# A change to a kernel

A Trainium2 kernel in Tile. Each change is traced through the code before it is run; then its result is given, and at the end why.

## The inputs

From the reference program:

~~~python
kernel_name = 'mk_macaron_d1_jaxref_r8_0ca6c4'
~~~

The reference program's inputs, by name, type and shape:

~~~text
L0_attn_x: float32 [8, 512, 128]
L0_attn_Wq: float32 [128, 128]
L0_attn_bq: float32 [128]
L0_attn_Wk: float32 [128, 128]
L0_attn_bk: float32 [128]
L0_attn_Wv: float32 [128, 128]
L0_attn_bv: float32 [128]
L0_attn_gamma: float32 [128]
L0_attn_beta: float32 [128]
L0_ffn_ln_gamma: float32 [128]
L0_ffn_ln_beta: float32 [128]
L0_ffn_router_w: float32 [8, 128]
L0_ffn_gate_up_w: float32 [8, 768, 128]
L0_ffn_down_w: float32 [8, 128, 384]
L0_ffn_shared_gate_up_w: float32 [256, 128]
L0_ffn_shared_down_w: float32 [128, 128]
~~~

## The kernel

This version passes the check below. Parts that the changes do not touch are left out, as marked.

~~~python
from contextlib import ExitStack
import concourse.bass as bass
import concourse.tile as tile
from concourse import mybir
from concourse.masks import make_identity
from concourse._compat import with_exitstack
F32 = mybir.dt.float32
F16 = mybir.dt.float16
U32 = mybir.dt.uint32
I32 = mybir.dt.int32
AF = mybir.ActivationFunctionType
ALU = mybir.AluOpType
AX = mybir.AxisListType
P = 128
H = 128
NB = 8
W = 4
NE = 8
NF = 3
FF = NF * P
EW = 3 * FF
TOPK = 32
EPS = 1e-5
NEG_SLOPE = 0.01
TINY = 2.0**-126
TAKEN = -3.0e38
NG = 2
GB = NB // NG
GW = GB * W
GT = GW * P
NT = 2 * GT // P + NE - 1
NTP = (NT + 3) // 4 * 4
# ... lines 33 to 39 stand in the diff
@with_exitstack
def kernel_body(
    ctx: ExitStack,
    tc: tile.TileContext,
    x: bass.AP,
    wqkvT: bass.AP,
    bqk: bass.AP,
    bv: bass.AP,
    attn_gamma: bass.AP,
    attn_beta: bass.AP,
    ffn_gb: bass.AP,
    router_wT: bass.AP,
    expert_w: bass.AP,
    sh_gate_upT: bass.AP,
    sh_downT: bass.AP,
    out: bass.AP,
):
    nc = tc.nc
    x_t = x.rearrange("b (w p) h -> b p w h", p=P)
    out_t = out.rearrange("b (w p) h -> b p w h", p=P)
    const = ctx.enter_context(tc.tile_pool(name="const", bufs=1))
    wts = ctx.enter_context(tc.tile_pool(name="wts", bufs=1))
    xpool = ctx.enter_context(tc.tile_pool(name="xpool", bufs=NB))
    grp = ctx.enter_context(tc.tile_pool(name="grp", bufs=2))
    one = ctx.enter_context(tc.tile_pool(name="one", bufs=1))
    front = ctx.enter_context(tc.tile_pool(name="front", bufs=GB))
    attn = ctx.enter_context(tc.tile_pool(name="attn", bufs=GB))
    work = ctx.enter_context(tc.tile_pool(name="work", bufs=2))
    small = ctx.enter_context(tc.tile_pool(name="small", bufs=2 * GB))
    hid = ctx.enter_context(tc.tile_pool(name="hid", bufs=3))
    gat = ctx.enter_context(tc.tile_pool(name="gat", bufs=4))
    ps_gu = ctx.enter_context(tc.tile_pool(name="ps_gu", bufs=3, space=bass.MemoryType.PSUM))
    ps_t = ctx.enter_context(tc.tile_pool(name="ps_t", bufs=1, space=bass.MemoryType.PSUM))
    ps_y = ctx.enter_context(tc.tile_pool(name="ps_y", bufs=1, space=bass.MemoryType.PSUM))
    ps_m = ctx.enter_context(tc.tile_pool(name="ps_m", bufs=3, space=bass.MemoryType.PSUM))
    dram = ctx.enter_context(tc.tile_pool(name="dram", bufs=1, space=bass.MemoryType.DRAM))
    xs = [xpool.tile([P, W, H], F32, tag="x", name=f"x_{b}") for b in range(NB)]
    for b in range(GB):
        nc.sync.dma_start(xs[b], x_t[b])
    gb = const.tile([P, 2], F32, tag="gb", name="gb")
    nc.sync.dma_start(gb, ffn_gb)
    rwT = const.tile([P, NE], F32, tag="rwT", name="rwT")
    nc.sync.dma_start(rwT, router_wT)
    gus = wts.tile([P, 2, P], F32, tag="gus", name="gu_sh")
# ... lines 84 to 89 stand in the diff
    bv_sb = const.tile([P, 1, H], F32, tag="bv", name="bv_sb")
# ... lines 91 to 98 stand in the diff
        nc.sync.dma_start(bqk_sb, bqk)
        nc.sync.dma_start(bv_sb[:, 0, :], bv.to_broadcast([P, H]))
        nc.sync.dma_start(ga_sb[:, 0, :], attn_gamma.to_broadcast([P, H]))
        nc.sync.dma_start(be_sb[:, 0, :], attn_beta.to_broadcast([P, H]))
    ident = const.tile([P, P], F32, tag="ident", name="ident")
    make_identity(nc, ident)
    mhalf = const.tile([P, GW], F32, tag="mhalf", name="mhalf")
    nc.gpsimd.memset(mhalf, -0.5)
    ones = const.tile([P, P], F32, tag="ones", name="ones")
    nc.gpsimd.memset(ones, 1.0)
    before = const.tile([P, P], F32, tag="before", name="before")
    nc.gpsimd.memset(before, 1.0)
    nc.gpsimd.affine_select(
        before, before, [[1, P]], ALU.is_gt, 0.0, base=0, channel_multiplier=-1
    )
    tri = const.tile([P, NE, NE], F32, tag="tri", name="tri")
    nc.gpsimd.memset(tri, 1.0)
    nc.gpsimd.affine_select(
        tri, tri, [[1, NE], [-1, NE]], ALU.is_ge, 0.0, base=0, channel_multiplier=0
    )
    zero = const.tile([1, H], F32, tag="zero", name="zero")
    nc.gpsimd.memset(zero, 0.0)
    def iota(name, shape, pattern, base=0, channel_multiplier=0, dtype=F32):
        t = const.tile(shape, dtype, tag=name, name=name)
        nc.gpsimd.iota(
            t, pattern, base=base, channel_multiplier=channel_multiplier,
            allow_small_or_imprecise_dtypes=True,
        )
        return t
    rev8 = iota("rev8", [P, 1, NE], [[0, 1], [-1, NE]], base=NE)
    lane = iota("lane", [P, 1, P], [[0, 1], [1, P]])
    tno = iota("tno", [P, 1, NTP], [[0, 1], [1, NTP]])
    fills = iota("fills", [P, 1, GW], [[0, 1], [P, GW]])
    toks = const.tile([P, 2, GW, 1], F16, tag="toks", name="toks")
    for k in range(2):
        sign = 1 - 2 * k
        nc.gpsimd.iota(
            toks[:, k], [[sign * P, GW], [0, 1]], base=sign, channel_multiplier=sign,
# ... lines 137 to 139 left out
    PAD = GW // 2
    csum = []
    for i in range(2):
        t = const.tile([P, PAD + GW, NE], F32, tag=f"cs{i}", name=f"csum_{i}")
        nc.gpsimd.memset(t[:, 0:PAD, :], 0.0)
        csum.append(t)
    def stats(src, name):
        st = small.tile([P, W, 6], F32, tag="st", name=f"st{name}")
        mv = small.tile([P, W, 2], F32, tag="mv", name=f"mv{name}")
        for w in range(W):
            nc.vector.bn_stats(st[:, w, :], src[:, w, :])
        for w in range(W):
            nc.vector.bn_aggr(mv[:, w, :], st[:, w, :])
        return mv
    def scales(mv, name, factor=1.0, eps=EPS):
        ve = small.tile([P, W], F32, tag="ve", name=f"ve{name}")
        nc.gpsimd.tensor_scalar(ve, mv[:, :, 1], factor, eps, ALU.mult, ALU.add)
        rstd = small.tile([P, W], F32, tag="rstd", name=f"rstd{name}")
        nc.gpsimd.tensor_tensor(rstd, ve, mhalf[:, 0:W], ALU.pow)
        return rstd
    def shifts(mv, rstd, name):
        nb = small.tile([P, W], F32, tag="nb", name=f"nb{name}")
        nc.vector.scalar_tensor_tensor(nb, mv[:, :, 0], -1.0, rstd, ALU.mult, ALU.mult)
        return nb
    def normalize(dst, src, mv, rstd):
        for w in range(W):
            nc.vector.tensor_scalar(
                dst[:, w, :], src[:, w, :], mv[:, w, 0:1], rstd[:, w : w + 1],
                ALU.subtract, ALU.mult,
            )
    def normalize_act(dst, src, rstd, nb):
        for w in range(W):
            nc.scalar.activation(
                dst[:, w, :], src[:, w, :], AF.Identity,
                bias=nb[:, w : w + 1], scale=rstd[:, w : w + 1],
            )
    def transposed(src, name, n=W):
        tp = ps_m.tile([P, W, P], F32, tag="m", name=name)
        for w in range(n):
            nc.tensor.transpose(tp[:, w, :], src[:, w, :], ident)
        return tp
    routed = {}
    class Routing:
        pass
    def begin(key, g):
        r = routed[key, g] = Routing()
        r.rows = dram.tile([1 + GT, H], F32, tag=f"n{key}{g}", name=f"rows_{key}_{g}")
        r.ys = dram.tile([1 + 2 * GT + NTP * P, H], F32, tag=f"y{key}{g}", name=f"ys_{key}_{g}")
# ... lines 188 to 194 stand in the diff
        nm = f"_{key}_{b}"
        mv = stats(xb, nm)
# ... lines 197 to 211 stand in the diff
        for w in range(W):
            nc.tensor.matmul(lg[:, w, 0:NE], nT[:, w, :], rwT, start=True, stop=True)
# ... lines 214 to 219 stand in the diff
        pg = ps_m.tile([P, W, P], F32, tag="m", name=f"pgs_{key}_{b}")
        nc.tensor.matmul(pg, gus[:, 0, :], nT, start=True, stop=True)
        yield 0.6
        s = work.tile([P, W, P], F32, tag="ss", name=f"ss_{key}_{b}")
        nc.scalar.activation(s, pg, AF.Silu)
        pu = ps_m.tile([P, W, P], F32, tag="m", name=f"pus_{key}_{b}")
        nc.tensor.matmul(pu, gus[:, 1, :], nT, start=True, stop=True)
        yield 0.6
        nc.vector.tensor_tensor(s, pu, s, ALU.mult)
        yield 0.7
        ysh = ps_m.tile([P, W, H], F32, tag="m", name=f"ysh_{key}_{b}")
        for w in range(W):
            nc.tensor.matmul(ysh[:, w, :], s[:, w, :], dns, start=True, stop=True)
        yield 0.6
        nc.vector.tensor_tensor(xb, ysh, xb, ALU.add)
        yield 0.7
    def route(key, g):
        r = routed[key, g]
        lgs = r.lgs
        full = [P, GW, NE]
        def big(tag):
            return one.tile(full, F32, tag=tag, name=f"{tag}_{key}_{g}")
        def col(tag):
            return one.tile([P, GW, 1], F32, tag=tag, name=f"{tag}_{key}_{g}")
        mx, sm, m0, m1, i0 = (col(t) for t in ("mx", "sm", "m0", "m1", "i0"))
        pr, eq, o0, o1 = (big(t) for t in ("pr", "eq", "o0", "o1"))
        nc.vector.tensor_reduce(mx[:, :, 0], lgs, AX.X, ALU.max)
        yield 0.32
        nc.vector.tensor_tensor(pr, lgs, mx.to_broadcast(full), ALU.subtract)
        yield 0.32
        nc.scalar.activation(pr, pr, AF.Exp)
        nc.vector.tensor_reduce(sm[:, :, 0], pr, AX.X, ALU.add)
        yield 0.32
        nc.vector.reciprocal(sm, sm)
        yield 0.32
        nc.vector.tensor_tensor(pr, pr, sm.to_broadcast(full), ALU.mult)
        yield 0.32
        nc.vector.scalar_tensor_tensor(pr, pr, TINY, pr, ALU.is_ge, ALU.mult)
        yield 0.32
        def first(o, m):
            nc.vector.tensor_reduce(m[:, :, 0], pr, AX.X, ALU.max)
            yield 0.32
            nc.vector.tensor_tensor(eq, pr, m.to_broadcast(full), ALU.is_equal)
            yield 0.32
            nc.vector.tensor_tensor(eq, eq, rev8.to_broadcast(full), ALU.mult)
            yield 0.32
            nc.vector.tensor_reduce(i0[:, :, 0], eq, AX.X, ALU.max)
            yield 0.32
            nc.vector.tensor_tensor(
                o, rev8.to_broadcast(full), i0.to_broadcast(full), ALU.is_equal
            )
            yield 0.32
        yield from first(o0, m0)
# ... lines 273 to 278 stand in the diff
        yield 0.32
        nc.vector.tensor_copy(a[:, PAD:, :], own)
        yield 0.32
        step = 1
        while step < GW:
            nc.vector.tensor_tensor(
                c[:, PAD:, :], a[:, PAD:, :], a[:, PAD - step : PAD + GW - step, :], ALU.add
            )
            yield 0.32
            a, c = c, a
            step *= 2
        yield 1.0
        rank = ps_m.tile([P, W, P], F32, tag="m", name=f"rank_{key}_{g}")
        rank = rank.rearrange("p a b -> p (a b)")[:, 0 : (GW + 1) * NE]
# ... lines 293 to 298 stand in the diff
        nc.vector.tensor_copy(cnt[:, :, 0], rank[:, GW, :])
        yield 0.2
        nc.vector.tensor_tensor(
            cmp, cnt.to_broadcast([P, NE, GW]), fills.to_broadcast([P, NE, GW]), ALU.is_gt
        )
        yield 0.32
        tiles = one.tile([P, 1, NE], F32, tag="tiles", name=f"tiles_{key}_{g}")
        nc.vector.tensor_reduce(tiles[:, 0, :], cmp, AX.X, ALU.add)
        yield 0.32
        upto = one.tile([P, NE, NE], F32, tag="upto", name=f"upto_{key}_{g}")
        nc.vector.tensor_tensor(upto, tri, tiles.to_broadcast([P, NE, NE]), ALU.mult)
        yield 0.32
        end = one.tile([P, 1, NE], F32, tag="end", name=f"end_{key}_{g}")
        nc.vector.tensor_reduce(end[:, 0, :], upto, AX.X, ALU.add)
        yield 0.32
        base = one.tile([P, 1, NE], F32, tag="base", name=f"base_{key}_{g}")
        nc.vector.tensor_tensor(base, end, tiles, ALU.subtract)
        yield 0.2
        nc.vector.tensor_scalar(base, base, float(P), None, ALU.mult)
        yield 0.2
        at = big("at")
        nc.vector.tensor_tensor(at, rank[:, 0:GW, :], base.to_broadcast(full), ALU.add)
        yield 0.2
        posf = one.tile([P, 2, GW], F32, tag="posf", name=f"posf_{key}_{g}")
        for k, o in ((0, o0), (1, o1)):
            nc.vector.tensor_tensor(eq, o, at, ALU.mult)
            yield 0.32
            nc.vector.tensor_reduce(posf[:, k, :], eq, AX.X, ALU.add)
            yield 0.32
        pos = one.tile([P, 2 * GW, 1], U32, tag="pos", name=f"pos_{key}_{g}")
        nc.vector.tensor_copy(pos[:, :, 0], posf.rearrange("p k w -> p (k w)"))
        yield 0.2
        lo = one.tile([P, 2 * GW, 1], U32, tag="lo", name=f"lo_{key}_{g}")
        nc.vector.tensor_scalar(lo, pos, P - 1, None, ALU.bitwise_and)
        yield 0.32
        hi = one.tile([P, 2 * GW, 1], U32, tag="hi", name=f"hi_{key}_{g}")
        nc.vector.tensor_scalar(hi, pos, 7, None, ALU.logical_shift_right)
        yield 0.32
        hot = one.tile([P, 2 * GW, NTP], F16, tag="hot", name=f"hot_{key}_{g}")
        nc.vector.tensor_tensor(
            hot, tno.to_broadcast([P, 2 * GW, NTP]), hi.to_broadcast([P, 2 * GW, NTP]),
            ALU.is_equal,
        )
        yield 1.5
        for k in range(2):
            h = hot[:, k * GW : (k + 1) * GW, :]
            nc.vector.tensor_tensor(h, h, toks[:, k].to_broadcast([P, GW, NTP]), ALU.mult)
            yield 0.8
        inv = ps_m.tile([P, W, P], F32, tag="m", name=f"inv_{key}_{g}")
# ... lines 348 to 354 stand in the diff
            )
            all_lanes.append(lanes)
            yield 1.2
        yield 1.0
        for q, lanes in zip(range(0, 2 * GW, part), all_lanes):
            for j in range(part):
                i = q + j
                nc.tensor.matmul(
                    inv, lanes[:, j, :], hot[:, i, :], start=(i == 0), stop=(i == 2 * GW - 1)
                )
        r.src = grp.tile([P, NTP], U32, tag="src", name=f"src_{key}_{g}")
        signed = one.tile([P, NTP], F32, tag="signed", name=f"signed_{key}_{g}")
        nc.vector.tensor_copy(signed, inv)
        yield 0.2
        nc.vector.scalar_tensor_tensor(r.src, signed, -1.0, signed, ALU.mult, ALU.max)
        yield 0.2
        whose = one.tile([P, NTP, NE], F32, tag="whose", name=f"whose_{key}_{g}")
        nc.vector.tensor_tensor(
            whose, end.to_broadcast([P, NTP, NE]),
            tno.rearrange("p o t -> p t o").to_broadcast([P, NTP, NE]), ALU.is_le,
        )
        yield 0.5
        ex = one.tile([P, NTP], F32, tag="ex", name=f"ex_{key}_{g}")
        nc.vector.tensor_reduce(ex, whose, AX.X, ALU.add)
        yield 0.5
        r.off = grp.tile([P, NTP], I32, tag="off", name=f"off_{key}_{g}")
        nc.vector.tensor_scalar(r.off, ex, float(NE - 1), float(EW), ALU.min, ALU.mult)
        yield 0.32
        second = one.tile([P, NTP], F32, tag="second", name=f"second_{key}_{g}")
        nc.vector.tensor_scalar(second, signed, 0.0, float(GT), ALU.is_lt, ALU.mult)
        yield 0.2
        r.dst = grp.tile([P, NTP], U32, tag="dst", name=f"dst_{key}_{g}")
        nc.vector.tensor_tensor(second, second, r.src, ALU.add)
        yield 0.2
        nobody = one.tile([P, NTP], F32, tag="nobody", name=f"nobody_{key}_{g}")
        nc.vector.scalar_tensor_tensor(nobody, signed, 0.0, spare, ALU.is_equal, ALU.mult)
# ... lines 391 to 415 stand in the diff
                self.got[c][:, j, :], None, self.r.rows,
# ... lines 417 to 438 stand in the diff
            pu = ps_gu.tile([P, FF], F32, tag="gu", name=f"pu_{self.nm}_{t}")
            nc.tensor.matmul(pu, xT, ew[:, bass.ds(o + FF, FF)], start=True, stop=True)
            s = hid.tile([P, NF, P], F32, tag="s", name=f"s_{self.nm}_{t}")
            nc.scalar.activation(s.rearrange("p f t -> p (f t)"), pg, AF.Silu)
            self.hs[t], self.ps[t] = s, pu
        def mult(self, t):
            sf = self.hs[t].rearrange("p f t -> p (f t)")
            nc.vector.tensor_tensor(sf, self.ps.pop(t), sf, ALU.mult)
        def flip(self, t):
            s = self.hs[t]
            tp = ps_t.tile([P, NF, P], F32, tag="t", name=f"hTp_{self.nm}_{t}")
            for f in range(NF):
                nc.tensor.transpose(tp[:, f, :], s[:, f, :], ident)
            hT = hid.tile([P, NF, P], F32, tag="hT", name=f"hT_{self.nm}_{t}")
            nc.scalar.copy(hT, tp)
# ... lines 454 to 460 stand in the diff
                nc.tensor.matmul(
# ... lines 462 to 480 stand in the diff
    def load(key, b):
        g, i = divmod(b, GB)
        r = routed[key, g]
        yg = r.yg[b] = gat.tile([P, 2, W, H], F32, tag="yg", name=f"yg_{key}_{b}")
        ys_t = r.ys[1 : 1 + 2 * GT, :].rearrange("(k b w p) h -> b k p w h", k=2, p=P, w=W)
        for k in range(2):
            nc.sync.dma_start(yg[:, k], ys_t[i, k])
    def combine(key, b):
        g, i = divmod(b, GB)
        r = routed[key, g]
        xb = xs[b]
        yg = r.yg[b]
        for w in range(W):
            for k in range(2):
                q = i * W + w
                nc.vector.scalar_tensor_tensor(
                    xb[:, w, :], yg[:, k, w, :], r.gates[:, k, q : q + 1], xb[:, w, :],
                    ALU.mult, ALU.add,
                )
            if w % 2:
                yield 1.4
    def attention(b):
        xb = xs[b]
        h = attn.tile([P, W, H], F32, tag="h", name=f"ha_{b}")
        mv = stats(xb, f"_a_{b}")
        yield 1.3
        rstd = scales(mv, f"_a_{b}")
        yield 0.2
        normalize_act(h, xb, rstd, shifts(mv, rstd, f"_a_{b}"))
        nc.gpsimd.tensor_tensor(xb, xb, be_sb.to_broadcast([P, W, H]), ALU.add)
        yield 0.5
        tp = transposed(h, f"hTp_{b}")
        yield 0.3
        hT = attn.tile([P, W, P], F32, tag="a0", name=f"haT_{b}")
        nc.scalar.copy(hT, tp)
        yield 0.3
        qkT, pqk = [], []
        for i, s in enumerate("qk"):
            pq = ps_m.tile([P, W, P], F32, tag="m", name=f"p{s}_{b}")
            nc.tensor.matmul(pq, wqkv[:, i, :], hT, start=True, stop=True)
            yield 0.4
            t = attn.tile([P, W, P], F32, tag=f"a{i + 1}", name=f"{s}T_{b}")
            nc.scalar.activation(t, pq, AF.Identity, bias=bqk_sb[:, i : i + 1])
            qkT.append(t)
        pv = ps_m.tile([P, W, H], F32, tag="m", name=f"pv_{b}")
        for w in range(W):
            nc.tensor.matmul(pv[:, w, :], hT[:, w, :], wqkv[:, 2, :], start=True, stop=True)
# ... lines 528 to 537 stand in the diff
        tk = attn.tile([P, W, P], F32, tag="a0", name=f"tk_{b}")
        src = sc
        for r in range(TOPK // 8):
            m8 = small.tile([P, W, 8], F32, tag="am8", name=f"am8_{b}_{r}")
            for w in range(W):
                nc.vector.max(m8[:, w, :], src[:, w, :])
            if r == 0:
                nm = small.tile([P, W], F32, tag="nm", name=f"nm_{b}")
                nc.vector.tensor_scalar(nm, m8[:, :, 0], -1.0, None, ALU.mult)
            yield 0.9
            for w in range(W):
                nc.vector.match_replace(tk[:, w, :], m8[:, w, :], src[:, w, :], TAKEN)
            src = tk
            yield 1.1
            if r == 0:
                for w in range(W):
                    nc.scalar.activation(
                        sc[:, w, :], sc[:, w, :], AF.Exp, bias=nm[:, w : w + 1]
# ... lines 556 to 566 stand in the diff
        po = ps_m.tile([P, W, H], F32, tag="m", name=f"po_{b}")
        for w in range(W):
            nc.tensor.matmul(po[:, w, :], pT[:, w, :], v[:, w, :], start=True, stop=True)
        yield 0.4
        o = attn.tile([P, W, H], F32, tag="a2", name=f"o_{b}")
        for w in range(W):
            nc.scalar.activation(o[:, w, :], po[:, w, :], AF.Copy, scale=rs[:, w, :])
        yield 0.4
        nc.vector.scalar_tensor_tensor(o, o, NEG_SLOPE, o, ALU.mult, ALU.max)
        yield 0.7
        nc.gpsimd.tensor_tensor(o, o, h, ALU.add)
        yield 0.3
        mv = stats(o, f"_o_{b}")
        yield 1.3
        rstd = scales(mv, f"_o_{b}")
        yield 0.2
        normalize_act(o, o, rstd, shifts(mv, rstd, f"_o_{b}"))
        yield 0.4
        nc.gpsimd.tensor_tensor(o, o, ga_sb.to_broadcast([P, W, H]), ALU.mult)
        yield 0.3
        nc.vector.tensor_tensor(xb, xb, o, ALU.add)
        yield 0.7
    def chain(*gens):
        for g in gens:
            yield from g
    def together(gens, lag=0, least=0.0):
        live, n = dict(enumerate(gens)), 0
        while live:
            spent = 0.0
            for i in list(live):
                if n >= i * lag:
                    try:
                        cost = next(live[i])
                    except StopIteration:
                        del live[i]
                        continue
                    spent += cost
                    yield cost
            n += 1
            if live and spent < least:
                yield least - spent
    class Beside:
        def __init__(self):
            self.gens, self.credit = [], 0.0
        def add(self, gen):
            self.gens.append(gen)
        def step(self):
            while self.gens:
                try:
                    return next(self.gens[0])
                except StopIteration:
                    self.gens.pop(0)
            return None
        def spend(self, us):
            self.credit += us
            while self.credit > 0:
                cost = self.step()
                if cost is None:
                    self.credit = 0.0
                    return
                self.credit -= cost
        def drain(self, until=lambda: False):
            while not until() and self.step() is not None:
                pass
            self.credit = 0.0
    def blocks(g):
        return range(g * GB, (g + 1) * GB)
    beside = Beside()
    def attend(g):
# ... lines 636 to 642 stand in the diff
        yield from route(1, g)
# ... lines 644 to 746 stand in the diff
    from concourse.bass_utils import run_bass_kernel_spmd
    a = {k: np.asarray(v) for k, v in inputs.items()}
    down = a["L0_ffn_down_w"].transpose(0, 2, 1).reshape(NE, NF, P, H).transpose(0, 2, 1, 3)
    arrays = {
        "x": a["L0_attn_x"],
        "wqkvT": np.stack([a["L0_attn_Wq"].T, a["L0_attn_Wk"].T, a["L0_attn_Wv"].T]),
        "bqk": np.stack([a["L0_attn_bq"], a["L0_attn_bk"]], axis=1),
        "bv": a["L0_attn_bv"][None],
        "attn_gamma": a["L0_attn_gamma"][None],
        "attn_beta": a["L0_attn_beta"][None],
        "ffn_gb": np.stack([a["L0_ffn_ln_gamma"], a["L0_ffn_ln_beta"]], axis=1),
        "router_wT": a["L0_ffn_router_w"].T,
        "expert_w": np.concatenate(
            [a["L0_ffn_gate_up_w"].transpose(0, 2, 1), down.reshape(NE, P, NF * H)], axis=2
        ),
        "sh_gate_upT": a["L0_ffn_shared_gate_up_w"].T,
        "sh_downT": a["L0_ffn_shared_down_w"].T,
    }
    arrays = {f"in_{k}": np.ascontiguousarray(v) for k, v in arrays.items()}
    nc = bacc.Bacc("TRN2", target_bir_lowering=False, num_devices=1)
    args = [
        nc.dram_tensor(k, v.shape, mybir.dt.from_np(v.dtype), kind="ExternalInput").ap()
        for k, v in arrays.items()
    ]
    out = nc.dram_tensor("out_x", a["L0_attn_x"].shape, F32, kind="ExternalOutput").ap()
    with tile.TileContext(nc) as tc:
        kernel_body(tc, *args, out)
    r = run_bass_kernel_spmd(nc, [arrays], core_ids=[0])
    return r.results[0]["out_x"]
~~~

## The check

Each version is built for the chip and then run in the instruction-level simulator with its race detector on. The run must end, and the outputs must be finite and agree with the reference within bounds. A version can fail by a data race, a semaphore race, a deadlock, NaN or inf, wrong values, a read of memory that it has not written, or a refusal by the build. The simulator fills memory that was never written with NaN and refuses most reads of bytes that still belong to an earlier tile. Tile gives a tile its slot at its first write; tiles of one tag take their slots in the order in which the code first writes them, while other ready work may be reordered; a deadlock over slots is found when the kernel is built.

## Change 1, to the kernel above

~~~diff
--- before.py
+++ after.py
@@ -33,7 +33,8 @@
 CH = 4
 LAG = 4
 LEAST = 1.5
-HEAD = 0.3
+HEAD = 1.5
+LANDING = 12.0
 AHEAD = 12
 LAST = 5
 BUDGET = (2.5, 4.2, 4.2, 2.5)
@@ -84,6 +85,8 @@
     nc.sync.dma_start(gus, sh_gate_upT.rearrange("h (c f) -> h c f", f=P))
     dns = wts.tile([P, H], F32, tag="dns", name="dn_sh")
     nc.sync.dma_start(dns, sh_downT)
+    for b in range(GB, NB):
+        nc.sync.dma_start(xs[b], x_t[b])
     ew = wts.tile([P, NE * EW], F32, tag="ew", name="ew")
     wqkv = const.tile([P, 3, H], F32, tag="wqkv", name="wqkv")
     bqk_sb = const.tile([P, 2], F32, tag="bqk", name="bqk_sb")
@@ -91,8 +94,6 @@
     ga_sb = const.tile([P, 1, H], F32, tag="ga", name="ga_sb")
     be_sb = const.tile([P, 1, H], F32, tag="be", name="be_sb")
     def load_rest():
-        for b in range(GB, NB):
-            nc.sync.dma_start(xs[b], x_t[b])
         for e in range(NE):
             nc.sync.dma_start(ew[:, e * EW : (e + 1) * EW], expert_w[e])
         nc.sync.dma_start(wqkv, wqkvT.rearrange("t h o -> h t o"))
@@ -188,7 +189,7 @@
         nc.sync.dma_start(r.rows[0:1, :], zero)
         r.lgs = grp.tile([P, GW, NE], F32, tag="lgs", name=f"lgs_{key}_{g}")
         r.nT, r.yg = {}, {}
-    def norm(key, b):
+    def norm(key, b, on_act=True):
         g, i = divmod(b, GB)
         r = routed[key, g]
         xb = xs[b]
@@ -197,15 +198,17 @@
         yield 1.3
         rstd = scales(mv, nm, 1.0 + EPS, EPS * EPS)
         yield 0.2
-        nb = shifts(mv, rstd, nm)
         n = front.tile([P, W, H], F32, tag="n1", name=f"n1_{key}_{b}")
-        normalize_act(n, xb, rstd, nb)
+        if on_act:
+            normalize_act(n, xb, rstd, shifts(mv, rstd, nm))
+        else:
+            normalize(n, xb, mv, rstd)
         rows_t = r.rows[1 : 1 + GT, :].rearrange("(b w p) h -> b p w h", p=P, w=W)
         nc.sync.dma_start(rows_t[i], n)
-        yield 1.0
+        yield 1.6
         tp = transposed(n, f"nTp_{key}_{b}")
         yield 0.2
-        nT = r.nT[b] = front.tile([P, W, P], F32, tag="nT", name=f"nT_{key}_{b}")
+        nT = r.nT[b] = front.tile([P, W, P], F32, tag="nT", bufs=2 * GB, name=f"nT_{key}_{b}")
         nc.scalar.activation(nT, tp, AF.Identity, bias=gb[:, 1:2], scale=gb[:, 0:1])
         yield 0.2
         lg = ps_m.tile([P, W, P], F32, tag="m", name=f"lg_{key}_{b}")
@@ -214,6 +217,30 @@
         yield 0.4
         nc.vector.tensor_copy(r.lgs[:, i * W : (i + 1) * W, :], lg[:, :, 0:NE])
         yield 0.3
+    def shared_early(key, b):
+        g = b // GB
+        xb, nT = xs[b], routed[key, g].nT[b]
+        pg = ps_m.tile([P, W, P], F32, tag="m", name=f"pgs_{key}_{b}")
+        nc.tensor.matmul(pg, gus[:, 0, :], nT, start=True, stop=True)
+        yield 0.6
+        s = work.tile([P, W, P], F32, tag="ss", name=f"ss_{key}_{b}")
+        nc.scalar.activation(s, pg, AF.Silu)
+        pu = ps_m.tile([P, W, P], F32, tag="m", name=f"pus_{key}_{b}")
+        nc.tensor.matmul(pu, gus[:, 1, :], nT, start=True, stop=True)
+        yield 0.6
+        u = work.tile([P, W, P], F32, tag="us", name=f"us_{key}_{b}")
+        nc.scalar.copy(u, pu)
+        yield 0.6
+        nc.gpsimd.tensor_tensor(s, u, s, ALU.mult)
+        yield 0.6
+        ysh = ps_m.tile([P, W, H], F32, tag="m", name=f"ysh_{key}_{b}")
+        for w in range(W):
+            nc.tensor.matmul(ysh[:, w, :], s[:, w, :], dns, start=True, stop=True)
+        yield 0.6
+        nc.scalar.copy(u, ysh)
+        yield 0.6
+        nc.gpsimd.tensor_tensor(xb, u, xb, ALU.add)
+        yield 0.6
     def shared(key, b):
         g = b // GB
         xb, nT = xs[b], routed[key, g].nT[b]
@@ -273,6 +300,10 @@
         nc.vector.scalar_tensor_tensor(pr, o0, -4.0, pr, ALU.mult, ALU.add)
         yield 0.32
         yield from first(o1, m1)
+        th = col("th")
+        r.gates = grp.tile([P, 2, GW], F32, tag="gates", name=f"gates_{key}_{g}")
+        nc.vector.tensor_tensor(th, m0, m1, ALU.subtract)
+        yield 0.2
         a, c = csum
         own = big("own")
         nc.vector.tensor_tensor(own, o0, o1, ALU.add)
@@ -293,6 +324,7 @@
         rank = rank.rearrange("p (w e) -> p w e", e=NE)
         nc.tensor.matmul(rank, ones, a[:, PAD - 1 :, :], start=True, stop=False)
         nc.tensor.matmul(rank[:, 0:GW, :], before, own, start=False, stop=True)
+        nc.scalar.activation(th, th, AF.Tanh, scale=0.5)
         yield 1.5
         cmp = one.tile([P, NE, GW], F32, tag="cmp", name=f"cmp_{key}_{g}")
         cnt = one.tile([P, NE, 1], F32, tag="cnt", name=f"cnt_{key}_{g}")
@@ -348,7 +380,7 @@
         inv = inv.rearrange("p a b -> p (a b)")[:, 0:NTP]
         part, all_lanes = 8, []
         for q in range(0, 2 * GW, part):
-            lanes = gat.tile([P, part, P], F16, tag="lanes", name=f"lanes_{key}_{g}_{q}")
+            lanes = gat.tile([P, part, P], F16, tag="lanes", bufs=3, name=f"lanes_{key}_{g}_{q}")
             nc.vector.tensor_tensor(
                 lanes, lane.to_broadcast([P, part, P]),
                 lo[:, q : q + part, :].to_broadcast([P, part, P]), ALU.is_equal,
@@ -391,25 +423,26 @@
         yield 0.2
         nc.vector.tensor_tensor(r.dst, second, nobody, ALU.add)
         yield 0.2
-        th = col("th")
-        nc.vector.tensor_tensor(th, m0, m1, ALU.subtract)
-        yield 0.32
-        nc.scalar.activation(th, th, AF.Tanh, scale=0.5)
-        r.gates = grp.tile([P, 2, GW], F32, tag="gates", name=f"gates_{key}_{g}")
         nc.vector.tensor_scalar(r.gates[:, 0, :], th[:, :, 0], 0.25, 0.25, ALU.mult, ALU.add)
-        yield 0.32
+        yield 0.2
         nc.vector.tensor_scalar(r.gates[:, 1, :], th[:, :, 0], -0.25, 0.25, ALU.mult, ALU.add)
-        yield 0.32
+        yield 0.2
     last_put = []
     apart = const.tile([1, 1], F32, tag="apart", name="apart")
     class Experts:
         def __init__(self, key, g):
             self.r, self.nm = routed[key, g], f"{key}_{g}"
-            self.got, self.offs, self.hs, self.ps, self.ys = {}, {}, {}, {}, {}
+            self.got, self.offs, self.hs, self.ps = {}, {}, {}, {}
+            self.ys, self.yb = {}, {}
             self.group = f"ys_{key}_{g}"
+            sizes = [1, 1, 2] if (key, g) == (0, 0) else [CH]
+            while sum(sizes) < NT:
+                sizes.append(min(CH, NT - sum(sizes)))
+            self.chunks = [(sum(sizes[:c]), n) for c, n in enumerate(sizes)]
+            self.where = [(c, j) for c, n in enumerate(sizes) for j in range(n)]
         def fetch(self, t):
             last_put.clear()
-            c, j = divmod(t, CH)
+            c, j = self.where[t]
             if j == 0:
                 self.got[c] = gat.tile([P, CH, H], F32, tag="xg", name=f"xg_{self.nm}_{c}")
             nc.gpsimd.indirect_dma_start(
@@ -417,22 +450,23 @@
                 bass.IndirectOffsetOnAxis(ap=self.r.src[:, t : t + 1], axis=0),
             )
         def turn(self, c):
-            n = min(CH, NT - c * CH)
+            t0, n = self.chunks[c]
             tp = transposed(self.got[c], f"xTp_{self.nm}_{c}", n)
-            xT = gat.tile([P, CH, P], F32, tag="xT", name=f"xT_{self.nm}_{c}")
+            xT = gat.tile([P, CH, P], F32, tag="xT", bufs=3, name=f"xT_{self.nm}_{c}")
             nc.scalar.activation(
                 xT[:, 0:n, :], tp[:, 0:n, :], AF.Identity, bias=gb[:, 1:2], scale=gb[:, 0:1]
             )
             _, vals = nc.values_load_multi_w_load_instructions(
-                self.r.off[0:1, c * CH : c * CH + CH], engines=[mybir.EngineType.PE],
+                self.r.off[0:1, t0 : t0 + n], engines=[mybir.EngineType.PE],
                 min_val=0, max_val=(NE - 1) * EW,
                 skip_runtime_bounds_check_because="clamped to the last expert's offset",
             )
             for j in range(n):
-                self.offs[c * CH + j] = vals[j]
+                self.offs[t0 + j] = vals[j]
             self.got[c] = xT
         def up(self, t):
-            xT = self.got[t // CH][:, t % CH, :]
+            c, j = self.where[t]
+            xT = self.got[c][:, j, :]
             o = self.offs[t]
             pg = ps_gu.tile([P, FF], F32, tag="gu", name=f"pg_{self.nm}_{t}")
             nc.tensor.matmul(pg, xT, ew[:, bass.ds(o, FF)], start=True, stop=True)
@@ -454,7 +488,7 @@
             self.hs[t] = hT
         def down(self, t):
             hT, o = self.hs.pop(t), self.offs[t]
-            c, j = divmod(t, CH)
+            c, j = self.where[t]
             if j == 0:
                 self.ys[c] = ps_y.tile([P, CH, H], F32, tag="y", name=f"y_{self.nm}_{c}")
             for f in range(NF):
@@ -462,19 +496,29 @@
                     self.ys[c][:, j, :], hT[:, f, :], ew[:, bass.ds(o + 2 * FF + f * H, H)],
                     start=(f == 0), stop=(f == NF - 1),
                 )
-        def bring(self, c):
-            n = min(CH, NT - c * CH)
-            yb = gat.tile([P, CH, H], F32, tag="yb", name=f"yb_{self.nm}_{c}")
-            nc.scalar.copy(yb[:, 0:n, :], self.ys[c][:, 0:n, :])
-            self.ys[c] = yb
+        def bring(self, t):
+            c, j = self.where[t]
+            n = self.chunks[c][1]
+            if c == len(self.chunks) - 1:
+                a, b = j, j + 1
+            elif j == n - 1:
+                a, b = 0, n
+            else:
+                return []
+            if a == 0:
+                self.yb[c] = gat.tile(
+                    [P, CH, H], F32, tag="yb", bufs=3, name=f"yb_{self.nm}_{c}"
+                )
+            nc.scalar.copy(self.yb[c][:, a:b, :], self.ys[c][:, a:b, :])
+            return range(t - (b - a) + 1, t + 1)
         def put(self, t):
-            c, j = divmod(t, CH)
+            c, j = self.where[t]
             if last_put:
                 nc.gpsimd.memset(apart, 0.0)
             last_put.append(t)
             put = nc.gpsimd.indirect_dma_start(
                 self.r.ys, bass.IndirectOffsetOnAxis(ap=self.r.dst[:, t : t + 1], axis=0),
-                self.ys[c][:, j, :], None,
+                self.yb[c][:, j, :], None,
             ).ins
             tc.declare_no_dep(put, group=self.group, reason="rows of other tokens")
             tc.add_to_no_dep_group(self.group, put)
@@ -528,10 +572,11 @@
         yield 0.4
         v = attn.tile([P, W, H], F32, tag="v", name=f"v_{b}")
         nc.vector.tensor_tensor(v, pv, bv_sb.to_broadcast([P, W, H]), ALU.add)
+        yield 0.7
         psc = ps_m.tile([P, W, P], F32, tag="m", name=f"psc_{b}")
         for w in range(W):
             nc.tensor.matmul(psc[:, w, :], qkT[0][:, w, :], qkT[1][:, w, :], start=True, stop=True)
-        yield 0.7
+        yield 0.4
         sc = attn.tile([P, W, P], F32, tag="sc", name=f"sc_{b}")
         nc.scalar.activation(sc, psc, AF.Copy, scale=float(H) ** -0.5)
         yield 0.3
@@ -556,11 +601,12 @@
                     )
         nc.vector.scalar_tensor_tensor(sc, tk, TAKEN, sc, ALU.is_equal, ALU.mult)
         yield 0.7
-        tp = transposed(sc, f"pTp_{b}")
         rs = small.tile([P, W, 1], F32, tag="rs", name=f"rs_{b}")
         nc.vector.tensor_reduce(rs[:, :, 0], sc, AX.X, ALU.add)
         nc.vector.reciprocal(rs, rs)
         yield 0.9
+        tp = transposed(sc, f"pTp_{b}")
+        yield 0.3
         pT = attn.tile([P, W, P], F32, tag="a1", name=f"pT_{b}")
         nc.scalar.copy(pT, tp)
         yield 0.3
@@ -636,7 +682,7 @@
         for b in blocks(g):
             load(0, b)
         begin(1, g)
-        yield 9.0
+        yield LANDING
         yield from together(
             (chain(combine(0, b), attention(b), norm(1, b)) for b in blocks(g)), LAG, LEAST
         )
@@ -644,103 +690,117 @@
     def finish(g):
         for b in blocks(g):
             load(1, b)
-        yield 6.0
+        yield LANDING
         for b in blocks(g):
             yield from combine(1, b)
             nc.sync.dma_start(out_t[b], xs[b])
+    def finish_last(g):
+        for b in blocks(g):
+            load(1, b)
+        r = routed[1, g]
+        for b in blocks(g):
+            xb, yg = xs[b], r.yg[b]
+            for w in range(W):
+                q = b % GB * W + w
+                nc.scalar.activation(
+                    yg[:, 1, w, :], yg[:, 1, w, :], AF.Copy, scale=r.gates[:, 1, q : q + 1]
+                )
+                nc.vector.scalar_tensor_tensor(
+                    xb[:, w, :], yg[:, 0, w, :], r.gates[:, 0, q : q + 1], xb[:, w, :],
+                    ALU.mult, ALU.add,
+                )
+            nc.gpsimd.tensor_tensor(xb, xb, yg[:, 1], ALU.add)
+            nc.sync.dma_start(out_t[b], xb)
+    fetchable = set()
     def ready(gen, stage):
         yield from gen
         fetchable.add(stage)
-    tc_guard = tc.manual_schedule()
-    with tc_guard:
-        for g in range(NG):
-            begin(0, g)
-        first = Beside()
-        first.add(together(norm(0, b) for b in blocks(0)))
-        first.drain()
-        load_rest()
-        fetchable = set()
-        nc.gpsimd.tensor_scalar(dns, dns, 0.5, None, ALU.mult)
-        other = Beside()
-        other.add(together((chain(shared(0, b), norm(0, b + GB)) for b in blocks(0)), 1))
-        other.add(together((shared(0, b) for b in blocks(1)), 1))
-        for cost in ready(route(0, 0), 0):
-            other.spend(cost * HEAD)
+    def rounds(gens, n):
+        for _ in range(n):
+            for g in gens:
+                next(g, None)
+    def stream():
         stages = [(0, 0), (0, 1), (1, 0), (1, 1)]
-        ex = []
         tiles = [(s, t) for s in range(len(stages)) for t in range(NT)]
-        asked = 0
-        def ask(n, upto):
-            nonlocal asked
-            while n and asked < min(upto, len(tiles)) and tiles[asked][0] in fetchable:
-                s, t = tiles[asked]
-                if s == len(ex):
-                    ex.append(Experts(*stages[s]))
-                ex[s].fetch(t)
-                asked += 1
-                n -= 1
-        def chunk_of(i):
-            s, t = tiles[i]
-            return s, t // CH
-        turned = set()
-        def turn(i):
-            if i < len(tiles) and chunk_of(i) not in turned:
-                s, c = chunk_of(i)
-                last = s * NT + min(NT, (c + 1) * CH)
-                if last <= asked:
-                    turned.add((s, c))
-                    ex[s].turn(c)
-        puts, brings = [], []
-        def put(n):
-            while n and puts:
-                s, t = puts.pop(0)
-                ex[s].put(t)
-                n -= 1
-        ask(AHEAD, AHEAD)
-        beside.gens = other.gens
-        beside.add(ready(route(0, 1), 1))
+        ex, turned, puts, asked = [], set(), [], 0
         for i in range(len(tiles) + 2):
             s, t = tiles[min(i, len(tiles) - 1)]
+            closing = t >= NT - 6
             if i < len(tiles):
                 if t == NT - LAST and s + 1 < len(stages):
                     beside.drain(lambda: s + 1 in fetchable)
-                ask(2, i + AHEAD)
+                n = AHEAD if i == 0 else 2
+                upto = i + (5 if closing else AHEAD)
+                while n and asked < min(upto, len(tiles)) and tiles[asked][0] in fetchable:
+                    u, v = tiles[asked]
+                    if u == len(ex):
+                        ex.append(Experts(*stages[u]))
+                    ex[u].fetch(v)
+                    asked += 1
+                    n -= 1
+            def turn(i):
+                if i < asked:
+                    u, v = tiles[i]
+                    c = ex[u].where[v][0]
+                    if (u, c) not in turned and u * NT + sum(ex[u].chunks[c]) <= asked:
+                        turned.add((u, c))
+                        ex[u].turn(c)
+            def put(n):
+                while n and puts:
+                    u, v = puts.pop(0)
+                    ex[u].put(v)
+                    n -= 1
+            if i < len(tiles):
                 turn(i)
                 ex[s].up(t)
-            budget = BUDGET[s]
-            for j in brings:
-                ex[j[0]].bring(j[1])
-            brings = []
-            beside.spend(budget / 2)
+            if 3 <= i:
+                u, v = tiles[i - 3]
+                puts += [(u, k) for k in ex[u].bring(v)]
+            beside.spend(BUDGET[s] / 2)
             if i < len(tiles):
                 ex[s].mult(t)
                 turn(i + 2)
             if 1 <= i <= len(tiles):
                 u, v = tiles[i - 1]
                 ex[u].flip(v)
-            put(1 if len(puts) <= CH else 2)
-            beside.spend(budget / 2)
+            put(2 if closing or len(puts) > CH else 1)
+            beside.spend(BUDGET[s] / 2)
             if 2 <= i:
                 u, v = tiles[i - 2]
                 ex[u].down(v)
-                if v % CH == CH - 1 or v == NT - 1:
-                    c = v // CH
-                    if v == NT - 1:
-                        put(-1)
-                        ex[u].bring(c)
-                        for k in range(c * CH, NT):
-                            ex[u].put(k)
-                        if u == 0 or u == 1:
-                            beside.add(ready(attend(u), u + 2))
-                            beside.add(together((shared(1, b) for b in blocks(u)), 1))
-                        if u == 2:
-                            beside.add(finish(0))
-                    else:
-                        brings.append((u, c))
-                        puts += [(u, k) for k in range(c * CH, (c + 1) * CH)]
+            if 3 <= i and tiles[i - 3][1] == NT - 1:
+                u = tiles[i - 3][0]
+                put(-1)
+                if u < 2:
+                    beside.add(ready(attend(u), u + 2))
+                    beside.add(together((shared(1, b) for b in blocks(u)), 1))
+                if u == 2:
+                    beside.add(finish(0))
+        u, v = tiles[-1]
+        puts += [(u, k) for k in ex[u].bring(v)]
+        put(-1)
+    with tc.manual_schedule():
+        for g in range(NG):
+            begin(0, g)
+        now = [norm(0, b, b % 2 == 1) for b in blocks(0)]
+        soon = [norm(0, b) for b in blocks(1)]
+        rounds(now, 3)
+        rounds(soon, 1)
+        nc.gpsimd.tensor_scalar(dns, dns, 0.5, None, ALU.mult)
+        rounds(now, 1)
+        rounds(now, 1)
+        rounds(soon, 1)
+        load_rest()
+        rounds(now, 3)
+        beside.add(together(soon))
+        beside.add(together((shared_early(0, b) for b in blocks(0)), 1))
+        for cost in ready(route(0, 0), 0):
+            beside.spend(cost * HEAD)
+        beside.add(together((shared(0, b) for b in blocks(1)), 1))
+        beside.add(ready(route(0, 1), 1))
+        stream()
         beside.drain()
-        for _ in finish(1):
-            pass
+        finish_last(1)
 def kernel(**inputs):
     import numpy as np
     import concourse.bacc as bacc
~~~

### Trace

1. Hunks in order.
 - Constants: HEAD 0.3 to 1.5, LANDING 12.0 added.
 - The loads of `xs[4..7]` move out of `load_rest` to before `ew`.
 - `norm`: `on_act` switch to `normalize`; tag `nT` goes to 8 bufs.
 - `shared_early` is new: tags `m` (ps_m, 3 banks), `ss` and new `us` (pool `work`, 2 bufs), with the product and the addition on GpSimd.
 - `route`: `th` and `gates` are declared earlier, Tanh after the rank matmuls; `lanes` goes to 3 bufs.
 - `Experts`: `chunks`/`where` tables, first sizes 1, 1, 2; `xT` and `yb` at 3 bufs; `bring` takes a tile number; `put` reads `self.yb`.
 - `attention`: `psc` and the `pTp` transpose each gain or move a yield.
 - `finish_last`, `rounds`, `stream` replace the old driver.

2. Moved loads. `xs[4..7]` are written by `nc.sync.dma_start(xs[b], x_t[b])` before `rounds(soon, 1)` emits `stats(xs[4..7])`. Writer precedes reader under the same names.

3. `normalize` operands: per-partition `mv[:, w, 0:1]` and `rstd[:, w : w + 1]`, both F32 SBUF, subtract then multiply on VectorE. Legal, and equal to scale rstd with bias -mean*rstd. `small` has 2*GB = 8 bufs; four `now` and four `soon` tiles of `mv`, `ve`, `rstd` make exactly 8.

4. The `now` rounds. Three trips emit stats, scales and `n`; the fourth emits four `tp` tiles in tag `m`, which has three banks. Can the fourth ever start? It needs one bank released by `nc.scalar.activation(nT, tp, ...)` of block 0. That activation needs only tp0, already written, and a free `nT` slot; nothing ahead of it on ScalarE needs tp3. So it frees the bank. The same holds for four `lg` tiles, released by VectorE copies that do not wait on later PE work.

5. SBUF space, bytes per partition, rounding small tiles up to 32.
 - const 8,096 (taking `spare`, whose line is left out, as [P, NTP] F32, 160); wts 1,024 + 512 + 36,864 = 38,400; xpool 16,384. Sum 62,880.
 - grp (512 + 3*160 + 128)*2 = 2,240; one 9,344; front 8,192 + 16,384 = 24,576. Sum 99,040.
 - attn six tags*4*2,048 = 49,152; work 4*2,048 = 8,192; small 416*8 = 3,328; hid 9,216. Sum 168,928.
 - gat: xg 8,192 + lanes 6,144 + yg 16,384 + xT 6,144 + yb 6,144 = 43,008. Total 211,936.
 The Trainium skill's SBUF page gives 224 KiB less 16 KiB of descriptor scratch, about 208 KiB. About 1 KiB is left, so no refusal is shown.

6. `shared_early` instructions: GpSimd reads `u` and `s`, both SBUF; PSUM is emptied by `nc.scalar.copy(u, pu)` and `nc.scalar.copy(u, ysh)`. The Trainium skill's PSUM page bars GpSimd from PSUM, and no GpSimd operand here is there. Legal operands.

7. Slots in `shared_early` under `together((shared_early(0, b) for b in blocks(0)), 1)`. With lag 1, generator i takes its first step in round n = i; within a round the order is 0, 1, 2, 3. Steps of one generator: (1) pg; (2) Silu into s, then pu; (3) copy u; (4) GpSimd product; (5) ysh, the last read of s; (6) copy u from ysh; (7) addition, the last read of u.
 - n=0: pg0.
 - n=1: Silu s0, pu0; pg1.
 - n=2: u0 from pu0; Silu s1, pu1; pg2.
 - n=3: product 0; u1 from pu1; Silu s2, pu2; pg3.
 - n=4: ysh0; product 1; u2 from pu2; Silu s3, pu3.
 - n=5: copy u0 from ysh0; ysh1; product 2; u3.
 - n=6: addition 0, freeing u0.

8. Question: where does s2 get its slot? `ss` has 2 bufs, held by s0 and s1. s0 is last read by `nc.tensor.matmul(ysh[:, w, :], s[:, w, :], dns, ...)` in n=4, s1 by ysh1 in n=5. So Silu s2, written in n=3, must wait for ysh0. That alone is only a forward wait; it hangs only if ysh0 needs something behind Silu s2.

9. What ysh0 needs: s0 after product 0, which needs u0. The u0 copy is ahead of Silu s2 on ScalarE, so that is satisfied. It also needs a bank of `m`. First writes in that tag run pg0, pu0, pg1, pu1, pg2, pu2, pg3, ysh0. By then pg0 and pg1 are freed by Silu s0 and s1, pu0 by copy u0, and pu1 by copy u1 (earlier than Silu s2 in n=3). Three remain: pg2, pu2, pg3, filling the three banks.

10. Can any of the three be freed without ysh0?
 - pg2 is freed by Silu s2, which waits for an `ss` slot, hence for ysh0 (or ysh1, later in the `m` order).
 - pu2 is freed by copy u2. `us` also has 2 bufs: u0 is held until addition 0, which follows ysh0; u1 longer. Copy u2 waits as well.
 - pg3 is freed by Silu s3, whose `ss` slot comes after s2's.
 All three lead back to ysh0. Reordering other ready ScalarE work does not help, because copy u2 and Silu s3 lack slots themselves. Extra `m` tiles from `route` placed between only add users.

11. Does old `shared` show the same shape? Its product is step 3 and ysh step 4, so ysh0 comes first in round n=3, before Silu s2. The added step for `nc.scalar.copy(u, pu)` delays ysh0 by one round; that is the difference which closes the cycle.

12. Could the four generators run unlagged or not reach n=3? Credit in `spend` only spreads the steps; `rounds` does not touch them, and `stream` resumes the same queue. Attend for stage 2 sits behind it, so all steps are emitted. The cycle is present however the credit falls.

13. Remaining places. `where` for (0,0): sizes 1, 1, 2, eight 4s, 3 sum to 39 = NT; the other stages, nine 4s and 3, also sum to 39. `off[0:1, t0 : t0 + n]` stays within 40. `bring` in the last chunk copies one column per tile, allocating `yb` at j = 0; `put` follows it in the list, so each read column is written. `finish_last` gives g0*y0 + x + g1*y1, the same sum. `th` is written before Tanh, and Tanh before `gates`. Nothing there fails on the printed lines.

14. Weighing. The sole fault is the slot cycle s2 -> ysh0 -> bank of pg2/pu2/pg3 -> s2, with `us` shut too. It follows from the tag order and three printed buffer counts, on every schedule that keeps that order. The forecast is that the build finds a deadlock over slots before any value is computed.

Verdict before the run: it deadlocks (chance of passing: 6 in 100).

### Result

The version deadlocked.

~~~text
DeadlockException: Deadlock detected!
Tile ss_0_2_531 (needed by I-532, InstActivation from kernel.py::227) is waiting for a slot of tag 'ss' of pool 'work' (bufs=2); all of that tag's slots are held by ss_0_0_506, ss_0_1_518.
Tile ysh_0_0_541 (needed by I-542, InstMatmult from kernel.py::238) is waiting for a slot of tag 'm' of pool 'ps_m' (bufs=3); all of that tag's slots are held by pgs_0_2_522, pgs_0_3_537, pus_0_2_533.
Tile lanes_0_0_24_609 (needed by I-610, InstTensorTensor from kernel.py::384) is waiting for a slot of tag 'lanes' of pool 'gat' (bufs=3); all of that tag's slots are held by lanes_0_0_0_601, lanes_0_0_16_607, lanes_0_0_8_605.
If the tiles on a line above must be live at the same time, raise bufs= for their tag or give some of them another tag.
  line 832, in kernel: with tile.TileContext(nc) as tc:
~~~

## Trying a fix

Steps 7 to 10 found it: ss_0_2 (I-532) needs ysh0's reads finished; ysh_0_0 (I-542) needs pgs_0_2, pus_0_2 or pgs_0_3 released. Generators need lag 2. The fourth lanes tile (I-610) waits behind them; its own release must also not follow interleaved stream work.

~~~diff
--- before.py
+++ after.py
@@ -380,5 +380,7 @@
         inv = inv.rearrange("p a b -> p (a b)")[:, 0:NTP]
         part, all_lanes = 8, []
+        yield 1.0
         for q in range(0, 2 * GW, part):
+            yield 1.2
             lanes = gat.tile([P, part, P], F16, tag="lanes", bufs=3, name=f"lanes_{key}_{g}_{q}")
             nc.vector.tensor_tensor(
@@ -387,6 +389,4 @@
             )
             all_lanes.append(lanes)
-            yield 1.2
-        yield 1.0
         for q, lanes in zip(range(0, 2 * GW, part), all_lanes):
             for j in range(part):
@@ -794,5 +794,5 @@
         rounds(now, 3)
         beside.add(together(soon))
-        beside.add(together((shared_early(0, b) for b in blocks(0)), 1))
+        beside.add(together((shared_early(0, b) for b in blocks(0)), 2))
         for cost in ready(route(0, 0), 0):
             beside.spend(cost * HEAD)
~~~

With lag 2, ysh0 precedes s2 and addition 0 precedes u2; at most two early tiles of m are pending, leaving a bank for rank or inv. The fourth lanes write is now directly followed by the matmuls that free the first, with no mult or flip between. No space is added. The risk is a hidden cycle in attention or the stream, or the tight SBUF total. Chance of passing: 76 in 100.

The patched version passed the check.

The run confirms that the patched version builds and passes the simulator's check; it was not run on a chip. Lag 2 cures the cycle and gives up some overlap between blocks in `shared_early`. "its own release" is wrong: the fourth `lanes` tile waits for an earlier one's release. That the moved yields were needed is not proven, since neither hunk ran alone; they give up work placed between the last comparison and the matmuls.

## Why change 1 failed

The rule: by the stated conditions, tiles of a tag are first written in code order; and a slot is free only after its tile's last access.

Before the change `shared`, chained with `norm`, ran there with lag 1: without a `us` copy, its `ysh` of block 0 came in round 3, ahead of block 2's Silu.

With lag 2, s2 in round 5 finds s0 already read in round 4, and addition 0 precedes u2 in round 6.

On a chip. The build stops while the instructions are being ordered, so no program exists and nothing reaches a chip.

The trace in hindsight. Steps 8 to 10 decided it, and they hold. The recount holds too: round 3 for s2, round 4 for ysh0, 39 tiles, 211,936 bytes.

The `lanes` tiles were not traced: 2*GW = 32 in parts of 8 gives four tiles on three slots. Their line of the message likely follows from the `m` cycle, since the matmuls into `inv` that release the first tile come later. Step 5 rests on an assumed size for `spare`.

The patched version passed with the same buffer counts and with `finish_last` and the chunk tables unchanged, which supports steps 5 and 13. It does not settle that the cycle was the sole fault, as step 14 has it, since the patch also moved the yields around the `lanes` tiles.

To carry over. When the steps, the lag or the buffer counts of interleaved generators change, list the first writes of each shared tag in the new round order. Take each instruction whose completion must free a slot of one tag: if it needs a slot of another tag, check that the tiles ahead of it there do not fill all of that tag's slots while their own releases wait for the slot it would free.
